# A change to a kernel

A Trainium2 kernel in raw Bass. Each change is traced through the code before it is run; then its result is given, and at the end why.

## The inputs

The reference program's inputs, by name, type and shape:

~~~text
x: float32 [8, 256, 512]
ctx_2048: float32 [8, 256, 512]
mask_BxS2_ff1: float32 [8, 256]
L0_xattn_Wq: float32 [512, 512]
L0_xattn_bq: float32 [512]
L0_xattn_Wk: float32 [512, 512]
L0_xattn_bk: float32 [512]
L0_xattn_Wv: float32 [512, 512]
L0_xattn_bv: float32 [512]
L0_xattn_Wqf: float32 [64, 32]
L0_xattn_Wkf: float32 [64, 32]
L0_xattn_Wo: float32 [512, 512]
L0_xattn_bo: float32 [512]
L0_ffn_w_gate: float32 [2048, 512]
L0_ffn_w_up: float32 [2048, 512]
L0_ffn_w_down: float32 [512, 2048]
L0_ffn_subln_weight: float32 [2048]
~~~

## The kernel

This version passes the check below. Parts that the changes do not touch are left out, as marked.

~~~python
from contextlib import ExitStack
import concourse.bass as bass
from concourse import mybir
F32 = mybir.dt.float32
F16 = mybir.dt.float16
BF16 = mybir.dt.bfloat16
I16 = mybir.dt.int16
I8 = mybir.dt.int8
ALU = mybir.AluOpType
ACT = mybir.ActivationFunctionType
AX_X = mybir.AxisListType.X
RADD = bass.bass_isa.ReduceOp.add
P = 128
B, S, H = 8, 256, 512
NH, HD, FD, FF = 16, 32, 64, 2048
T = B * S
NT = T // P
GT = 4
G = NT // GT
GN = GT * P
BPG = GN // S
TPB = S // P
KC = H // P
PAIRS = NH // 2
FK = FF // P
NC = 3 * KC
ROUND = 1.5 * 2.0 ** 23
CW = FF // 2
NCH = NC * FF // CW
CPM = NCH // 3
KVW = 2 * HD + 2
XT = 3
STATS2_AT = range(1, 7)
LARGEST2_AT, SCALE2_AT, QUANTISE2_AT, CUBES2_AT = 7, 8, (9, 10), 10
QUAD = P // HD
W_SCALE = 16.0
F_SCALE = 4.0
KV_DOWN = 2.0 ** -8
DEN_SCALE = W_SCALE * F_SCALE * 4.0
LN_EPS, SUB_EPS, CLIP_EPS, DEN_EPS = 1e-5, 1e-6, 1e-5, 1e-8
def units(text):
    return [(u[0], int(u[1:])) for u in text.split()]
TURNS = [
    units(
        "F0 F1 F2 F3 F4 F5 F6 F7 Q0 Q1 S0 S1 S2 S3 "
        "R0 R1 R2 R3 Q2 Q3 K0 V0 R4 R5 R6 R7 K1 K2 "
        "N0 N1 K3 N2 N3 N4 N5 V1 V2 W0 N6 N7 V3 "),
    units(
        "F0 F1 F2 F3 O0 F4 F5 O1 F6 F7 S0 S1 Q0 Q1 "
        "Q2 O2 R0 R1 R2 R3 K0 V0 Q3 S2 S3 K1 R4 R5 "
        "R6 R7 O3 K2 V1 N0 N1 N2 N3 N4 N5 V2 K3 V3 "
        "N6 N7 W0 "),
    units(
        "F0 F1 F2 F3 O0 O1 F4 F5 F6 F7 Q0 S0 S1 Q1 "
        "O2 S2 S3 Q2 R0 R1 R2 R3 V0 Q3 O3 R4 R5 R6 "
        "R7 K0 V1 N0 N1 K1 N2 N3 K2 N4 N5 N6 N7 K3 "
        "V2 V3 W0 "),
    units(
        "F0 F1 O0 F2 F3 F4 F5 F6 F7 Q0 S0 S1 Q1 S2 "
        "S3 Q2 Q3 R0 R1 R2 R3 R4 R5 R6 R7 O1 N0 N1 "
        "N2 N3 N4 N5 N6 N7 O2 O3 P0 P1 P2 P3 "),
]
ACT_AFTER = [
    {
        ("S", 1): (("wo",),),
        ("R", 1): (("weigh", 0),),
        ("R", 2): (("kvh",),),
        ("Q", 2): (("weigh", 1), ("weigh", 2)),
        ("K", 0): (("root1",),),
        ("R", 6): (("norm", 0),),
        ("R", 7): (("weigh", 3),),
        ("K", 1): (("norm", 1),),
        ("K", 2): (("weigh", 4),),
        ("N", 2): (("weigh", 5),),
        ("N", 3): (("norm", 2), ("weigh", 6)),
        ("V", 1): (("weigh", 7),),
        ("V", 2): (("norm", 3),),
    },
    {
        ("F", 0): (("weigh", 0),),
        ("O", 0): (("chunk", 0),),
        ("F", 5): (("chunk", 1),),
        ("O", 1): (("root1",), ("chunk", 2)),
        ("S", 0): (("chunk", 3), ("norm", 0)),
        ("Q", 1): (("weigh", 1),),
        ("O", 2): (("norm", 1),),
        ("R", 0): (("chunk", 4),),
        ("R", 1): (("norm", 2),),
        ("K", 0): (("weigh", 2),),
        ("S", 3): (("chunk", 5),),
        ("O", 3): (("weigh", 3), ("kvh",), ("weigh", 4)),
        ("N", 0): (("root2",),),
        ("N", 1): (("chunk", 6),),
        ("N", 2): (("chunk", 7),),
        ("V", 2): (("weigh", 5), ("weigh", 6)),
        ("V", 3): (("weigh", 7),),
        ("W", 0): (("norm", 3),),
    },
    {
        ("F", 3): (("chunk", 0),),
        ("O", 0): (("chunk", 1),),
        ("F", 4): (("chunk", 2), ("root1",)),
        ("S", 1): (("chunk", 3),),
        ("Q", 1): (("norm", 0),),
        ("O", 2): (("weigh", 0),),
        ("S", 2): (("chunk", 4),),
        ("R", 1): (("kvh",),),
        ("V", 0): (("weigh", 1), ("norm", 1)),
        ("Q", 3): (("chunk", 5),),
        ("R", 7): (("norm", 2),),
        ("K", 0): (("chunk", 6), ("chunk", 7)),
        ("V", 1): (("root2",), ("norm", 3)),
        ("N", 2): (("weigh", 2),),
        ("N", 4): (("weigh", 3),),
        ("N", 6): (("weigh", 4), ("weigh", 5)),
        ("N", 7): (("weigh", 6),),
        ("K", 3): (("weigh", 7),),
    },
    {
        ("S", 1): (("chunk", 0),),
        ("Q", 2): (("kvh",),),
        ("O", 1): (("chunk", 1),),
# ... lines 123 to 131 left out
DVE_AFTER = [
# ... lines 133 to 168 left out
STAGES = {
# ... lines 170 to 174 left out
    "R": "qfT: query features, transposed",
    "N": "numerators and denominators of the attention",
    "O": "output projection",
    "W": "total of a matrix's absolute raw weights, on all partitions",
}
PER = {s: sum(1 for u in TURNS[1] if u[0] == s) for s in STAGES}
def turn(o):
    found = []
    for s, i in TURNS[o]:
        stage, g = {"O": ("O", o - 1), "P": ("O", o), "K": ("K", o + 1), "V": ("V", o + 1)}.get(s, (s, o))
        found.append((stage, g, i))
    return found
def lay_out():
    bank, before, held = {}, {}, {}
# ... lines 189 to 191 left out
    for o in range(G):
        n = 0
        for u in turn(o):
            if u[0] in "NS" and u[2] % 2 == 0 and n % 8 == 7:
                n += 1
            bank[u], before[u] = n % 8, held[n % 8]
# ... lines 198 to 200 left out
BANK, BEFORE = lay_out()
class Chain:
    def __init__(self, eng, sem):
        self.eng, self.sem, self.base, self.turn, self.per, self.n = eng, sem, 0, None, 0, 0
    def start(self, turn=None, per=0, turns=1):
        self.turn, self.per, self.n, self.turns = turn, per, 0, turns
    def end(self):
        assert self.turn is None or self.n == self.per, (self.n, self.per)
        self.base += self.n * self.turns
    def __call__(self, instruction):
        self.n += 1
        instruction.then_inc(self.sem, 1)
        at = self.base + self.n
        if self.turn is not None:
            at = self.turn * self.per + at
        self.eng.wait_ge(self.sem, at)
def layer_kernel(nc, x, ctxT, maskT, wqT, wkT, wvT, woT, wqfT, wkfT, bqT, bkT, bv, bo, wffn, sublnw, out):
    with ExitStack() as top:
        def keep(name, shape, dt=F32):
            return top.enter_context(nc.sbuf_tensor(name, shape, dt))
        ps = top.enter_context(nc.psum_tensor("ps", [P, 8, 512], F32))
        xs = keep("xs", [P, NT, H])
        tern = keep("tern", [P, NC, FF], BF16)
        xq = keep("xq", [P, NT, H], I8)
        xmax = keep("xmax", [P, NT])
# ... lines 226 to 230 left out
        xqb_ok = top.enter_context(nc.semaphore("xqb_ok"))
        xqT_in = [top.enter_context(nc.semaphore(f"xqT_in_{k}")) for k in range(XT)]
        ln2 = SecondLN(keep, lambda name: top.enter_context(nc.semaphore(name)), xs, xq, xmax)
# ... lines 234 to 236 left out
def attention(nc, ps, xs, tern, area, ln2, wmean, x, ctxT, maskT, wqT, wkT, wvT, woT, wqfT, wkfT,
              bqT, bkT, bv, bo, wffn, xqb, xqT, xqb_ok, xqT_in):
    with ExitStack() as ctx:
        def sb(name, shape, dt=F32):
            return ctx.enter_context(nc.sbuf_tensor(name, shape, dt))
        def sem(name):
            return ctx.enter_context(nc.semaphore(name))
# ... lines 244 to 292 left out
        RAW = NC * FF // 2 // CW
# ... lines 294 to 337 left out
        def split_x(n):
            return o2[:, n % 2, :] if n in (2, 3) else xn2[:, n % 2, :]
        def normed(n):
            return o32[:, n - 1, :] if n in (1, 2) else xn[:, :]
        def landed(n):
            return 16 * (n // 2 + 1)
        def raw_place(m, j):
            if m == 0:
                return j, 1
            if m == 1:
                return (CPM + j // 2, 1) if j % 2 else (CPM // 2 + j // 2, 2)
            return CPM + j % 4, 2 if j >= CPM // 2 else 3
        SUM_ORDER = ((0, 1, 2, 3, 4, 5, 6, 7), (1, 3, 5, 7, 0, 2, 4, 6), (4, 5, 6, 7, 0, 1, 2, 3))
        def chunk_source(c):
            m, j = divmod(c, CPM)
            if m == 2 and j >= CPM // 2:
                return again[j - CPM // 2]
            return raw[:, raw_place(m, j)[0]]
        block = ctx.enter_context(nc.Block())
        @block.sync
        def _(sp):
# ... lines 359 to 378 left out
            def raw_chunk(m, j):
                slot = raw_place(m, j)[0]
                sp.dma_start(raw[:, slot], wffn[m * CPM + j]).then_inc(raw_in[slot], 16)
            def raw_up_odd(k):
                sp.wait_ge(w_low, 2)
                raw_chunk(1, 2 * k + 1)
            def raw_up_even(k):
                sp.wait_ge(rounded, CPM // 2 + k + 1)
                raw_chunk(1, 2 * k)
            def raw_down_late(k):
                sp.wait_ge(rounded, CPM + 2 * k + 2)
                raw_chunk(2, CPM // 2 + k)
            def raw_down_early(k):
                sp.wait_ge(weighed, 2 * CPM + k + 1)
                raw_chunk(2, k)
            def raw_down_again(k):
                if k < 2:
                    sp.wait_ge(filled["V"], G * GT)
                else:
                    sp.wait_ge(filled["Q"], G * KC)
                sp.dma_start(again[k], wffn[2 * CPM + CPM // 2 + k]).then_inc(again_in[k], 16)
            def load_x(o):
                if o < G:
                    sp.dma_start(xs[:, o * GT:(o + 1) * GT, :], x_dram[o]).then_inc(x_in[o], 16)
            def load_context(o):
                if o < G:
                    sp.wait_ge(ctx_split, o * KC)
                    sp.dma_start(ctxf, ctx_dram[o]).then_inc(ctx_in[o], 16)
            def turn_x(o, t):
                if o == G:
                    return
                n = o * GT + t
                if o > 0:
                    sp.wait_ge(filled["Q"], o * KC)
                sp.wait_ge(feat_ok, 1)
                sp.wait_ge(xn_split, n + 1)
                sp.dma_start_transpose(xT[:, :, t * P:t * P + P], split_x(n)).then_inc(xT_in[n % 2], 16)
            def turn_o(o, t):
                n = o * GT + t
                sp.wait_ge(wk_low, KC)
                if o > 0:
                    sp.wait_ge(filled["O"], (o - 1) * GT + t + 1)
                sp.wait_ge(o_split, n + 1)
                sp.dma_start_transpose(oT[:, :, t * P:t * P + P], o2[:, n % 2, :]).then_inc(oT_in[n % 2], 16)
# ... lines 423 to 481 left out
            for j in range(2):
                sp.wait_ge(xqb_ok, j + 1)
                sp.dma_start_transpose(xqT[:, j], xqb[:, j, :]).then_inc(xqT_in[j], 16)
        @block.gpsimd
        def _(pool):
            nc.gpsimd.memset(featf, 0.0).then_inc(feat_zero, 1)
            nc.gpsimd.memset(magic[:, 0:1], ROUND).then_inc(magic_ok, 1)
            nc.gpsimd.memset(magic[:, 1:2], -ROUND).then_inc(magic_ok, 1)
            nc.gpsimd.memset(zero[:, :], 0.0).then_inc(magic_ok, 1)
            nc.gpsimd.memset(ones[:, :], 1.0).then_inc(magic_ok, 1)
            nc.gpsimd.memset(kvf[:, :, :, :], 0.0).then_inc(kv_zero, 1)
            def mask_columns(o):
                if o == G:
                    return
                if o > 0:
                    pool.wait_ge(filled["S"], o * 2 * BPG)
                for m, v in ((maskh, vh), (maskl, vl)):
                    nc.gpsimd.tensor_copy(v[:, :, :, 2 * HD], m[:, o * GT:o * GT + GT].unsqueeze(2)
                                          .broadcast_to((P, GT, PAIRS))).then_inc(mask_cols, 1)
            def context_high(o):
                if o == G:
                    return
                pool.wait_ge(ctx_in[o], 16)
                pool.wait_ge(filled["K"], o * KC)
                pool.wait_ge(filled["V"], o * GT)
                pool.wait_ge(magic_ok, 3)
                nc.gpsimd.tensor_tensor(ctxh[:, 0, :], ctxf[:, 0, :], zero[:, :].broadcast_to((P, GN)), ALU.add)\
                    .then_inc(ctx_high, 1)
                for c in range(1, KC):
                    nc.gpsimd.tensor_scalar(ctxh[:, c, :], ctxf[:, c, :], 1.0, 0.0, ALU.mult, ALU.add)\
                        .then_inc(ctx_high, 1)
            def context_low(o):
                if o == G:
                    return
                for c in range(KC):
                    pool.wait_ge(ctx_high, o * KC + c + 1)
                    nc.gpsimd.tensor_tensor(ctxl[:, c, :], ctxf[:, c, :], ctxh[:, c, :], ALU.subtract)\
                        .then_inc(ctx_split, 1)
            def add_bias(o, t):
                pool.wait_ge(bo_in, 16)
                pool.wait_ge(xn_ok, o * GT + t + 1)
                xt = xs[:, o * GT + t, :]
                nc.gpsimd.tensor_tensor(xt, xt, bob[:, :], ALU.add).then_inc(xb_ok, 1)
            def x_tile(o, t):
                n = o * GT + t
                pool.wait_ge(xn_ok, n + 1)
                if n > 3:
                    pool.wait_ge(xT_in[n % 2], landed(n - 2))
                pool.wait_ge(magic_ok, 3)
                x, both = normed(n), split_x(n)
                nc.gpsimd.tensor_tensor(both[:, 0:H], x, zero[:, :].broadcast_to((P, H)), ALU.add).then_inc(xn_high, 1)
                pool.wait_ge(xn_high, n + 1)
                nc.gpsimd.tensor_tensor(both[:, H:2 * H], x, both[:, 0:H], ALU.subtract).then_inc(xn_split, 1)
            def o_tile(o, t):
                n = o * GT + t
                pool.wait_ge(drained["N"], 2 * n + 2)
                if n > 1:
                    pool.wait_ge(oT_in[n % 2], landed(n - 2))
                else:
                    pool.wait_ge(xT_in[n % 2], landed(GT - 2 + n))
                nc.gpsimd.tensor_tensor(o2[:, n % 2, 0:H], o32[:, n % 2, :], zero[:, :].broadcast_to((P, H)), ALU.add)\
                    .then_inc(o_high, 1)
                pool.wait_ge(o_high, n + 1)
                nc.gpsimd.tensor_tensor(o2[:, n % 2, H:2 * H], o32[:, n % 2, :], o2[:, n % 2, 0:H], ALU.subtract)\
                    .then_inc(o_split, 1)
            def kv_low(o):
                pool.wait_ge(kv_high, o + 1)
                nc.gpsimd.tensor_tensor(kvl[:, :], kvf[:, :], kvh[:, :], ALU.subtract).then_inc(kv_split, 1)
            for t in range(GT):
                x_tile(0, t)
            pool.wait_ge(bias_ok, 4)
            mask_columns(0)
            context_high(1)
# ... lines 555 to 609 left out
            add_bias(3, 3)
            pool.wait_ge(quantised, 2)
            for j in range(2):
                nc.gpsimd.tensor_copy(xqb[:, j, :], ln2.xq[:, j, :]).then_inc(xqb_ok, 1)
        @block.scalar
        def _(act):
# ... lines 616 to 620 left out
            def weight(n):
                act.wait_ge(w_in[n], 16)
                nc.scalar.activation(wh[n][:, :, :], wf[n], ACT.Copy, scale=W_SCALE).then_inc(w_high, 1)
            def hi(stage, count, out, in_, func, **kw):
                act.wait_ge(filled[stage], count)
                nc.scalar.activation(out, in_, func, **kw).then_inc(high[stage], 1)
            def hi_k(o, m):
                hi("K", o * KC + m + 1, qkTh[:, m, :], ps[:, BANK["K", o, m], :], ACT.Identity, bias=bqk[:, 0, m:m + 1])
            def hi_v(o, t):
                hi("V", o * GT + t + 1, vh[:, t, :, 0:2 * HD],
                   ps[:, BANK["V", o, t], :].rearrange("p (a e) -> p a e", a=PAIRS),
                   ACT.Copy, scale=masks[:, o * GT + t:o * GT + t + 1])
            def root(var, ready, to, done, count):
                act.wait_ge(ready, count)
                nc.scalar.activation(to[:, :], var[:, :], ACT.Sqrt).then_inc(done, 1)
            def normalise(o, t):
                n = o * GT + t
                act.wait_ge(rstd_ok, o + 1)
                if n > 2:
                    act.wait_ge(xn_split, n if n > GT - 1 else 1)
                nc.scalar.activation(normed(n), xs[:, n, :], ACT.Identity, bias=shift[:, t:t + 1],
                                     scale=rstd[:, t:t + 1]).then_inc(xn_ok, 1)
# ... lines 643 to 659 left out
            def weigh(m, n):
                slot, uses = raw_place(m, SUM_ORDER[m][n])
                if m == 0 and n == 0:
                    act.wait_ge(w_low, 1)
                act.wait_ge(raw_in[slot], 16 * uses)
                c = m * CPM + n
                if c > 0:
                    act.wait_ge(weighed, c)
                nc.scalar.activation(junk, raw[:, slot], ACT.Abs, accum_out=wsum[:, c:c + 1]).then_inc(weighed, 1)
# ... lines 669 to 681 left out
            def extra(o, what, at):
                if what == "kvh":
# ... lines 684 to 686 left out
                    nc.scalar.activation(kvh[:, :], kvf[:, :], ACT.Copy).then_inc(kv_high, 1)
                if what == "wo" and o == 0:
                    weight("o")
                if what == "weigh" and o < 3:
                    weigh(o, at)
                if what == "root1" and o + 1 < G:
                    root(lnv, ln_var, sd, ln_sd, o + 2)
                if what == "norm" and o + 1 < G:
                    normalise(o + 1, at)
                if what == "root2" and o > 0:
                    root(ln2.var, ln2.var_ok, ln2.sd, ln2.sd_ok, o)
                if what == "chunk" and o > 0:
                    chunk((o - 1) * CPM + at)
            for o in range(G):
                for at, (stage, g, i) in zip(TURNS[o], turn(o)):
                    if stage in "FQRKV":
# ... lines 703 to 713 left out
                        elif stage == "R":
                            act.wait_ge(filled["S"], g * 2 * BPG + (2 if i < QUAD else 4))
                            hi("R", g * PAIRS + i + 1, qf[0][:, i, :], acc, ACT.Relu)
                        elif stage == "K":
                            act.wait_ge(filled["R"], o * PAIRS + (i // 2 + 1) * QUAD)
                            hi_k(g, i)
                        elif stage == "V":
                            act.wait_ge(filled["S"], o * 2 * BPG + (2 if i < TPB else 4))
                            hi_v(g, i)
                    for what, *n in ACT_AFTER[o].get(at, ()):
                        extra(o, what, n[0] if n else None)
        @block.vector
        def _(dve):
# ... lines 727 to 733 left out
            def weight(n, count):
                dve.wait_ge(w_high, count)
                nc.vector.scalar_tensor_tensor(out=wl[n][:, :, :], in0=wf[n], scalar=W_SCALE,
                                               in1=wh[n][:, :, :], op0=ALU.mult, op1=ALU.subtract)\
                    .then_inc(w_low, 1)
            def low(stage, count, out, in0, in1, scalar, op0):
                dve.wait_ge(high[stage], count)
                nc.vector.scalar_tensor_tensor(out=out, in0=in0, scalar=scalar, in1=in1, op0=op0,
                                               op1=ALU.subtract).then_inc(drained[stage], 1)
            def low_k(o, m):
                low("K", o * KC + m + 1, qkTl[:, m, :], ps[:, BANK["K", o, m], :], qkTh[:, m, :], bqk[:, 0, m:m + 1],
                    ALU.add)
            def low_v(o, t):
                low("V", o * GT + t + 1, vl[:, t, :, 0:2 * HD],
                    ps[:, BANK["V", o, t], :].rearrange("p (a e) -> p a e", a=PAIRS),
                    vh[:, t, :, 0:2 * HD], masks[:, o * GT + t:o * GT + t + 1], ALU.mult)
            def first_stats(o):
                if o > 0:
                    dve.wait_ge(x_in[o], 16)
                for t in range(GT):
                    if o == 0:
                        dve.wait_ge(x0_in[t], 16)
                    nc.vector.bn_stats(st[:, t, :], xs[:, o * GT + t, :])
                mean_and_variance(nc, dve, link, st, mv, lnv, ln_var)
            def first_ln(o):
                dve.wait_ge(ln_sd, o + 1)
                newton(nc, link, sd, lnv, nt0, rstd)
                nc.vector.scalar_tensor_tensor(out=shift[:, :], in0=mv[:, :, 0], scalar=-1.0, in1=rstd[:, :],
                                               op0=ALU.mult, op1=ALU.mult).then_inc(rstd_ok, 1)
# ... lines 763 to 786 left out
            def sums(o, b):
# ... lines 788 to 792 left out
                kv = kvf[:, b]
                halves = [(slice(64 * s, 64 * s + 64), slice(HD * s, HD * s + HD)) for s in range(2)]
                for r, e in halves:
                    ins = nc.vector.tensor_tensor(kv[r, :, e], bvb[r], acc[r, :, 2 * HD:2 * HD + 1]
# ... lines 797 to 817 left out
            def added(o, i):
                n = o * GT + i
                dve.wait_ge(filled["O"], n + 1)
                dve.wait_ge(xb_ok, n + 1)
                nc.vector.scalar_tensor_tensor(out=xs[:, n, :], in0=ps[:, BANK["O", o, i], :], scalar=1.0 / W_SCALE,
                                               in1=xs[:, n, :], op0=ALU.mult, op1=ALU.add).then_inc(drained["O"], 1)
            def weight_scale(m):
                dve.wait_ge(filled["W"], m + 1)
                link(nc.vector.reduce_sum(wmean[:, m:m + 1], ps[:, BANK["W", m, 0], 0:CPM], AX_X))
                link(nc.vector.tensor_scalar(wmean[:, m:m + 1], wmean[:, m:m + 1], 1.0 / (H * FF), CLIP_EPS,
                                             ALU.mult, ALU.max))
                nc.vector.reciprocal(winv[:, m:m + 1], wmean[:, m:m + 1]).then_inc(winv_ok, 1)
            def extra(o, what, n):
                if what == "wo" and o == 0:
                    weight("o", 2)
                if o < G - 1:
# ... lines 834 to 846 left out
            for o in range(G):
                for at, (stage, g, i) in zip(TURNS[o], turn(o)):
                    acc = ps[:, BANK[stage, g, i], :]
                    if stage == "F":
                        t, h = divmod(i, 2)
                        parts = [k[:, t].rearrange("p (j h n) -> p j h n", j=2, h=2)[:, :, h] for k in kf]
                        low("F", g * 2 * GT + i + 1, parts[1], acc.rearrange("p (j n) -> p j n", j=2), parts[0],
                            0.0, ALU.max)
                    elif stage == "Q":
                        low("Q", g * KC + i + 1, qkTl[:, i, :], acc, qkTh[:, i, :], bqk[:, 1, i:i + 1], ALU.add)
                    elif stage == "S" and i % 2 == 1:
                        sums(g, i // 2)
                    elif stage == "R":
                        low("R", g * PAIRS + i + 1, qf[1][:, i, :], acc, qf[0][:, i, :], 0.0, ALU.max)
                    elif stage == "K":
                        low_k(g, i)
                    elif stage == "V":
                        low_v(g, i)
                    elif stage == "N" and i % 2 == 1:
                        divided(g, i // 2)
                    elif stage == "O":
# ... lines 868 to 870 left out
                    for what, *n in DVE_AFTER[o].get(at, ()):
                        extra(o, what, n[0] if n else None)
        @block.tensor
        def _(pe):
            def products(acc, pairs, first=True, last=True):
                for n, (a, b) in enumerate(pairs):
                    mm = nc.tensor.matmul(acc, a, b, start=first and n == 0, stop=last and n == len(pairs) - 1)
                return mm
            def split(a, b):
                return [(a[0], b[0]), (a[0], b[1]), (a[1], b[0])]
            def channels_first(n, src, c, m):
                return split([w[:, c, m * P:(m + 1) * P] for w in (wh[n], wl[n])], [s[:, c, :] for s in src])
            def tokens_first(n, src, c, t):
                return split([s[:, c, t * P:(t + 1) * P] for s in src], [w[:, c, :] for w in (wh[n], wl[n])])
            def bank_free(stage, o, i):
                before, group, index = BEFORE[stage, o, i]
                pe.wait_ge(winv_ok if before == "W" else drained[before], group * PER[before] + index + 1)
            def key_features(o, t):
                for h in range(2):
# ... lines 890 to 893 left out
                for c in range(KC):
                    for n, (k, f) in enumerate(terms):
                        for h in range(2):
                            rows = slice(64 * h, 64 * h + 64)
                            acc = ps[:, BANK["F", o, 2 * t + h], :].rearrange("p (j r k f) -> p j k r f", j=2, r=2, k=2)
                            mm = nc.tensor.matmul(acc[:, c // 2, c % 2], k[rows, c, t * P:(t + 1) * P],
                                                  f[rows, 0, P * h:P * h + P], start=(n == 0),
                                                  stop=(n == len(terms) - 1))
                            if n == len(terms) - 1 and c == KC - 1:
                                mm.then_inc(filled["F"], 1)
            def query_features(o, j):
# ... lines 905 to 908 left out
                for n, (f, q) in enumerate(terms):
                    for k in range(2):
                        for r in range(QUAD):
                            rows = slice(HD * r, HD * r + HD)
                            mm = nc.tensor.matmul(ps[FD * k:FD * k + FD, BANK["R", o, QUAD * j + r], :],
                                                  f[rows, 1, FD * r:FD * r + FD], q[rows, 2 * j + k, :],
                                                  start=(n == 0), stop=(n == len(terms) - 1))
                            if n == len(terms) - 1 and k == 1:
                                mm.then_inc(filled["R"], 1)
            def unit(stage, o, i):
# ... lines 919 to 931 left out
                elif stage == "Q":
                    pe.wait_ge(w_low, 1)
                    for k in range(2):
                        pe.wait_ge(xT_in[k], landed(o * GT + 2 + k))
                    mm = products(ps_bank, [x for c in range(KC) for x in channels_first("q", xTs, c, i)])
                elif stage == "V":
                    pe.wait_ge(ctx_split, (o + 1) * KC)
                    mm = products(ps_bank, [x for c in range(KC) for x in tokens_first("v", (ctxh, ctxl), c, i)])
                elif stage == "O":
                    pe.wait_ge(w_low, 2)
                    pe.wait_ge(oT_in[i % 2], landed(o * GT + i))
                    mm = products(ps_bank, [x for c in range(KC) for x in tokens_first("o", oTs, c, i)])
                elif stage == "W":
# ... lines 945 to 983 left out
def mean_and_variance(nc, dve, link, stats, means, var, ready):
    dve.drain()
    for t in range(GT):
        i = nc.vector.bn_aggr(means[:, t, :], stats[:, t, :])
    link(i)
    nc.vector.tensor_scalar(var[:, :], means[:, :, 1], LN_EPS, None, ALU.add).then_inc(ready, 1)
class SecondLN:
    def __init__(self, keep, sem, xs, xq, xmax):
        self.xs, self.xq, self.xmax = xs, xq, xmax
        self.stats = keep("ln2_stats", [P, GT, 6])
        self.means = keep("ln2_means", [P, GT, 2])
        self.var, self.sd = keep("ln2_var", [P, GT]), keep("ln2_sd", [P, GT])
        self.t, self.rstd = keep("ln2_t", [P, GT]), keep("ln2_rstd", [P, GT])
        self.ends = keep("ln2_ends", [P, 2, GT])
        self.qscale = keep("ln2_qscale", [P, GT])
        self.var_ok, self.sd_ok = sem("ln2_var_ok"), sem("ln2_sd_ok")
    def statistics(self, nc, dve, g, o, t):
        dve.drain()
        tile = self.xs[:, bass.ds(g * GT + (o * GT + t), 1), :]
        nc.vector.bn_stats(self.stats[:, t, :], tile)
        nc.vector.tensor_reduce(self.ends[:, 0, t:t + 1], tile, AX_X, ALU.max)
        nc.vector.tensor_reduce(self.ends[:, 1, t:t + 1], tile, AX_X, ALU.min)
    def statistic(self, nc, g, t, j):
        tile = self.xs[:, g * GT + t, :]
        if j == 0:
            nc.vector.bn_stats(self.stats[:, t, :], tile)
        else:
            nc.vector.tensor_reduce(self.ends[:, j - 1, t:t + 1], tile, AX_X, (ALU.max, ALU.min)[j - 1])
    def largest(self, nc, dve, link):
        ends, mean = self.ends, self.means[:, :, 0]
        mean_and_variance(nc, dve, link, self.stats, self.means, self.var, self.var_ok)
        nc.vector.tensor_tensor(ends[:, 0, :], ends[:, 0, :], mean, ALU.subtract)
        link(nc.vector.tensor_tensor(ends[:, 1, :], mean, ends[:, 1, :], ALU.subtract))
        link(nc.vector.tensor_tensor(ends[:, 0, :], ends[:, 0, :], ends[:, 1, :], ALU.max))
    def scale(self, nc, dve, link, g, o):
        ends, q = self.ends, self.qscale
        dve.wait_ge(self.sd_ok, g + (o + 1))
        newton(nc, link, self.sd, self.var, self.t, self.rstd)
        link(nc.vector.tensor_tensor(ends[:, 0, :], ends[:, 0, :], self.rstd[:, :], ALU.mult))
        nc.vector.tensor_scalar(self.xmax[:, bass.ds(g * GT + o * GT, GT)], ends[:, 0, :], CLIP_EPS, None, ALU.max)
        link(nc.vector.tensor_scalar(ends[:, 1, :], ends[:, 0, :], CLIP_EPS, None, ALU.max))
        link(nc.vector.reciprocal(q[:, :], ends[:, 1, :]))
        link(nc.vector.scalar_tensor_tensor(out=q[:, :], in0=q[:, :], scalar=127.0, in1=self.rstd[:, :],
                                            op0=ALU.mult, op1=ALU.mult))
    def quantise(self, nc, g, o, tiles):
        for t in tiles:
            at = bass.ds(g * GT + (o * GT + t), 1)
            i = nc.vector.tensor_scalar(self.xq[:, at, :], self.xs[:, at, :], self.means[:, t, 0:1],
                                        self.qscale[:, t:t + 1], ALU.subtract, ALU.mult)
        return i
def newton(nc, link, sd, var, t, rstd):
    link(nc.vector.reciprocal(rstd[:, :], sd[:, :]))
    link(nc.vector.tensor_tensor(t[:, :], rstd[:, :], rstd[:, :], ALU.mult))
    link(nc.vector.tensor_tensor(t[:, :], t[:, :], var[:, :], ALU.mult))
    link(nc.vector.tensor_scalar(t[:, :], t[:, :], -0.5, 1.5, ALU.mult, ALU.add))
    link(nc.vector.tensor_tensor(rstd[:, :], rstd[:, :], t[:, :], ALU.mult))
def ffn(nc, ps, xs, tern, xq, xqb, xqT, xqb_ok, xqT_in, xmax, ln2, wmean, sublnw, out):
    with ExitStack() as ctx:
        def sb(name, shape, dt=F32):
            return ctx.enter_context(nc.sbuf_tensor(name, shape, dt))
        def sem(name):
            return ctx.enter_context(nc.semaphore(name))
        NB = FF // 512
        PAIRED = 3
        R2 = 4
        HALF = FF // 2
        subln = sb("subln", [P, FF])
        relu = sb("relu", [P, 2, 512])
        relu2 = sb("relu2", [P, R2, 512])
        acts = sb("acts", [P, 2, FF])
        actg = sb("actg", [P, 2, FF])
        square = sb("square", [P, FF], BF16)
        aq = sb("aq", [P, 2, FF], BF16)
        aqT = sb("aqT", [P, 2, FK, P], BF16)
        res = sb("res", [P, 2, H])
        cube = sb("cube", [P, NT])
        cube2 = sb("cube2", [P, NT])
        down_scale = sb("down_scale", [P, 1])
        k3 = sb("k3", [P, 1])
        ssq, sd, top = sb("ssq", [P, NT]), sb("sdf", [P, NT]), sb("top", [P, NT])
        qs, dq = sb("qs", [P, NT]), sb("dq", [P, NT])
        amax = sb("amax", [P, NT, 2])
        mx, inv = sb("mx", [P, 1]), sb("inv", [P, 1])
        var, nt, rstd = sb("var", [P, 2]), sb("nt", [P, 2]), sb("rstdf", [P, 2])
        magic_up = sb("magic_up", [P, 1])
        eps = sb("eps", [P, 1])
        subln_in, magic_ok = sem("subln_in"), sem("magic_ok")
        G_filled, U_filled, relu_ok, relu2_ok = sem("G_filled"), sem("U_filled"), sem("relu_ok"), sem("relu2_ok")
        acts_ok, actg_ok, ssq_ok = sem("acts_ok"), sem("actg_ok"), sem("ssq_ok")
        cube_ok, sd_ok, qs_ok = sem("cube_ok"), sem("sd_ok"), sem("qs_ok")
        scaled_ok, aq_ok = sem("scaled_ok"), sem("aq_ok")
        D_filled, res_ok = sem("D_filled"), sem("res_ok")
        aqT_in = [sem(f"aqT_in_{k}") for k in range(2)]
        last_aqT_in = [sem(f"last_aqT_in_{h}") for h in range(2)]
        out_done = [sem(f"out_done_{k}") for k in range(2)]
        chain = sem("ffn_chain")
        gate_w = [tern[:, c, :] for c in range(KC)]
        up_w = [tern[:, KC + c, :] for c in range(KC)]
        down_w = tern[:, 2 * KC:3 * KC, :].rearrange("p c (k n) -> p (c k) n", n=H)
        out_dram = out.rearrange("(t p) h -> t p h", p=P)
        def gate_bank(u):
            return ps[:, 2 * (u % PAIRED), :]
        def up_bank(u):
            return ps[:, 2 * (u % PAIRED) + 1, :]
        def down_bank(s):
            return ps[:, 6 + s % 2, :]
        def landed(s, ring):
            return 16 * (s // ring + 1)
        block = ctx.enter_context(nc.Block())
        @block.sync
        def _(sp):
            sp.dma_start(subln[:, :], sublnw.rearrange("(a n) -> a n", a=1).broadcast_to((P, FF)))\
                .then_inc(subln_in, 16)
            for s in range(NT + 3):
                if s >= 3:
                    t = s - 3
                    sp.wait_ge(res_ok, t + 1)
                    sp.dma_start(out_dram[t], res[:, t % 2, :]).then_inc(out_done[t % 2], 16)
                j = s + 2
                if j < NT:
                    sp.wait_ge(xqb_ok, j + 1)
                    if j >= XT:
                        sp.wait_ge(U_filled, NB * (j - XT + 1))
                    sp.dma_start_transpose(xqT[:, j % XT], xqb[:, j % 2, :]).then_inc(xqT_in[j % XT], 16)
                if s == NT:
                    sp.wait_ge(D_filled, s - 2)
                    for h in range(2):
                        sp.wait_ge(aq_ok, s + h)
                        sp.dma_start_transpose(aqT[:, (s - 1) % 2, FK // 2 * h:FK // 2 * h + FK // 2],
                                               aq[:, (s - 1) % 2, HALF * h:HALF * h + HALF])\
                            .then_inc(last_aqT_in[h], 16)
                elif 1 <= s < NT:
                    sp.wait_ge(aq_ok, s)
                    if s >= 3:
                        sp.wait_ge(D_filled, s - 2)
                    sp.dma_start_transpose(aqT[:, (s - 1) % 2], aq[:, (s - 1) % 2, :])\
                        .then_inc(aqT_in[(s - 1) % 2], 16)
            for k in range(2):
                sp.wait_ge(out_done[k], 16 * NT // 2)
        @block.gpsimd
        def _(pool):
            nc.gpsimd.memset(magic_up[:, :], ROUND).then_inc(magic_ok, 1)
            nc.gpsimd.memset(eps[:, :], SUB_EPS).then_inc(magic_ok, 1)
            for s in range(NT):
                j = s + 2
                if j < NT:
                    pool.wait_ge(xqT_in[s % XT], landed(s, XT))
                    nc.gpsimd.tensor_copy(xqb[:, j % 2, :], xq[:, j, :]).then_inc(xqb_ok, 1)
                if s == 0:
                    pool.wait_ge(subln_in, 16)
                if s > 1:
                    pool.wait_ge(aq_ok, s - 1)
                for c in range(NB):
                    q = slice(512 * c, 512 * c + 512)
                    pool.wait_ge(acts_ok, NB * s + c + 1)
                    nc.gpsimd.tensor_tensor(actg[:, s % 2, q], acts[:, s % 2, q], subln[:, q], ALU.mult)\
                        .then_inc(actg_ok, 1)
        @block.scalar
        def _(act):
            def quarter(s, c):
                u = NB * s + c
                act.wait_ge(G_filled, u + 1)
                if u >= 2:
                    act.wait_ge(relu2_ok, u - 1)
                nc.scalar.activation(relu[:, u % 2, :], gate_bank(u), ACT.Relu).then_inc(relu_ok, 1)
                act.wait_ge(relu_ok, u + 1)
                if u >= R2:
                    act.wait_ge(acts_ok, u - R2 + 1)
                nc.scalar.activation(relu2[:, u % R2, :], relu[:, u % 2, :], ACT.Square).then_inc(relu2_ok, 1)
            def squares(s):
                act.wait_ge(acts_ok, NB * s + NB)
                if s > 0:
                    act.wait_ge(ssq_ok, s)
                nc.scalar.activation(square[:, :], acts[:, s % 2, :], ACT.Square, accum_out=ssq[:, s:s + 1])\
                    .then_inc(ssq_ok, 1)
            def root(s):
                act.wait_ge(magic_ok, 2)
                act.wait_ge(cube_ok, 1 if s < NT - GT else 2)
                act.wait_ge(ssq_ok, s + 1)
                nc.scalar.activation(sd[:, s:s + 1], ssq[:, s:s + 1], ACT.Sqrt, bias=eps[:, :],
                                     scale=cube2[:, s:s + 1]).then_inc(sd_ok, 1)
            def scaled(s):
                act.wait_ge(qs_ok, s + 1)
                width = FF if s < NT - 1 else HALF
                for at in range(0, FF, width):
                    part = actg[:, s % 2, at:at + width]
                    nc.scalar.activation(part, part, ACT.Identity, bias=magic_up[:, :], scale=qs[:, s:s + 1])\
                        .then_inc(scaled_ok, 1)
            for s in range(NT + 1):
                if s < NT:
                    quarter(s, 0)
                if s > 0:
                    squares(s - 1)
                    root(s - 1)
                if s < NT:
                    quarter(s, 1)
                    quarter(s, 2)
                if s > 0:
                    scaled(s - 1)
                if s < NT:
                    quarter(s, 3)
                if s == LARGEST2_AT:
                    act.wait_ge(ln2.var_ok, G)
                    nc.scalar.activation(ln2.sd[:, :], ln2.var[:, :], ACT.Sqrt).then_inc(ln2.sd_ok, 1)
        @block.vector
        def _(dve):
            link = Chain(dve, chain)
            link.start()
            def cubes(c):
                link(nc.vector.tensor_tensor(cube[:, c], xmax[:, c], xmax[:, c], ALU.mult))
                link(nc.vector.tensor_tensor(cube[:, c], cube[:, c], xmax[:, c], ALU.mult))
                link(nc.vector.tensor_scalar(cube[:, c], cube[:, c], k3[:, 0:1], None, ALU.mult))
                link(nc.vector.tensor_tensor(cube2[:, c], cube[:, c], cube[:, c], ALU.mult))
                i = nc.vector.tensor_scalar(cube2[:, c], cube2[:, c], 1.0 / FF, None, ALU.mult)
                i.then_inc(cube_ok, 1)
            link(nc.vector.tensor_tensor(k3[:, :], wmean[:, 0:1], wmean[:, 0:1], ALU.mult))
            link(nc.vector.tensor_scalar(k3[:, :], k3[:, :], wmean[:, 1:2], 127.0 ** -3, ALU.mult, ALU.mult))
            nc.vector.tensor_scalar(down_scale[:, :], wmean[:, 2:3], 1.0 / 127.0, None, ALU.mult)
            cubes(slice(0, NT - GT))
            def multiply(s, c):
                u = NB * s + c
                dve.wait_ge(relu2_ok, u + 1)
                dve.wait_ge(U_filled, u + 1)
                nc.vector.tensor_tensor(acts[:, s % 2, 512 * c:512 * c + 512], relu2[:, u % R2, :],
                                        up_bank(u), ALU.mult).then_inc(acts_ok, 1)
            def largest(s, h):
                dve.wait_ge(actg_ok, NB * s + 2 * h + 2)
                return nc.vector.tensor_reduce(amax[:, s, h:h + 1],
                                               actg[:, s % 2, HALF * h:HALF * h + HALF], AX_X,
                                               ALU.max, apply_absolute_value=True)
            def quantiser(s):
                col = slice(s, s + 1)
                link(largest(s, 1))
                link(nc.vector.scalar_tensor_tensor(out=mx[:, :], in0=amax[:, s, 0:1], scalar=amax[:, s, 1:2],
                                                    in1=cube[:, col], op0=ALU.max, op1=ALU.mult))
                dve.wait_ge(sd_ok, s + 1)
                link(nc.vector.scalar_tensor_tensor(out=top[:, col], in0=sd[:, col], scalar=CLIP_EPS,
                                                    in1=mx[:, :], op0=ALU.mult, op1=ALU.max))
                link(nc.vector.reciprocal(inv[:, :], top[:, col]))
                nc.vector.tensor_scalar(qs[:, col], inv[:, :], 127.0, cube[:, col], ALU.mult, ALU.mult)\
                    .then_inc(qs_ok, 1)
            def result_scales(pair):
                link(nc.vector.tensor_tensor(var[:, :], ssq[:, pair], cube2[:, pair], ALU.mult))
                link(nc.vector.tensor_scalar(var[:, :], var[:, :], SUB_EPS, None, ALU.add))
                newton(nc, link, sd[:, pair], var, nt, rstd)
                link(nc.vector.scalar_tensor_tensor(out=dq[:, pair], in0=rstd[:, :], scalar=down_scale[:, 0:1],
                                                    in1=top[:, pair], op0=ALU.mult, op1=ALU.mult))
            def whole(s):
                if s > 1:
                    dve.wait_ge(aqT_in[s % 2], landed(s - 2, 2))
                width = FF if s < NT - 1 else HALF
                for h in range(FF // width):
                    dve.wait_ge(scaled_ok, s + h + 1)
                    part = slice(width * h, width * h + width)
                    nc.vector.tensor_scalar(aq[:, s % 2, part], actg[:, s % 2, part], ROUND, None, ALU.subtract)\
                        .then_inc(aq_ok, 1)
            def result(s):
                dve.wait_ge(D_filled, s + 1)
                if s > 1:
                    dve.wait_ge(out_done[s % 2], landed(s - 2, 2))
                nc.vector.scalar_tensor_tensor(out=res[:, s % 2, :], in0=down_bank(s), scalar=dq[:, s:s + 1],
                                               in1=xs[:, s, :], op0=ALU.mult, op1=ALU.add).then_inc(res_ok, 1)
            def last_group(s):
                if s in STATS2_AT:
                    for n in (2 * STATS2_AT.index(s), 2 * STATS2_AT.index(s) + 1):
                        ln2.statistic(nc, G - 1, *divmod(n, 3))
                if s == LARGEST2_AT:
                    ln2.largest(nc, dve, link)
                if s == SCALE2_AT:
                    ln2.scale(nc, dve, link, 0, G - 1)
                if s in QUANTISE2_AT:
                    half = 2 * QUANTISE2_AT.index(s)
                    link(ln2.quantise(nc, 0, G - 1, (half, half + 1)))
                if s == CUBES2_AT:
                    cubes(slice(NT - GT, NT))
            dve.drain()
            for s in range(NT + 3):
                if s < NT:
                    multiply(s, 0)
                if 1 <= s <= NT:
                    quantiser(s - 1)
                if s == NT:
                    whole(s - 1)
                if s >= 3:
                    result(s - 3)
                last_group(s)
                if s < NT:
                    multiply(s, 1)
                    multiply(s, 2)
                if s in range(2, NT + 1, 2):
                    result_scales(slice(s - 2, s))
                if 1 <= s < NT:
                    whole(s - 1)
                if s < NT:
                    multiply(s, 3)
                    largest(s, 0)
            link.end()
        @block.tensor
        def _(pe):
            def gate_up(s, c):
                u = NB * s + c
                pe.wait_ge(xqT_in[s % XT], landed(s, XT))
                for weights, acc, free, fill in ((gate_w, gate_bank(u), relu_ok, G_filled),
                                                 (up_w, up_bank(u), acts_ok, U_filled)):
                    if u >= PAIRED:
                        pe.wait_ge(free, u - PAIRED + 1)
                    for k in range(KC):
                        mm = nc.tensor.matmul(acc, xqT[:, s % XT, k, :], weights[k][:, 512 * c:512 * c + 512],
                                              start=(k == 0), stop=(k == KC - 1))
                    mm.then_inc(fill, 1)
            def down(s):
                if s < NT - 1:
                    pe.wait_ge(aqT_in[s % 2], landed(s, 2))
                if s >= 2:
                    pe.wait_ge(res_ok, s - 1)
                for k in range(FK):
                    if s == NT - 1 and k % (FK // 2) == 0:
                        pe.wait_ge(last_aqT_in[k // (FK // 2)], 16)
                    mm = nc.tensor.matmul(down_bank(s), aqT[:, s % 2, k, :], down_w[:, k, :],
                                          start=(k == 0), stop=(k == FK - 1))
                mm.then_inc(D_filled, 1)
            for s in range(NT + 2):
                if s < NT:
                    for c in range(NB):
                        gate_up(s, c)
                if s >= 2:
                    down(s - 2)
def kernel(**inputs):
    import numpy as np
    import concourse.bacc as bacc
    from concourse.bass_utils import run_bass_kernel_spmd
    a = {k.removeprefix("L0_xattn_").removeprefix("L0_ffn_"): np.asarray(v) for k, v in inputs.items()}
    def cols(v):
        return np.ascontiguousarray(v.reshape(-1, P).T)
    def blocks(w):
        return w.reshape(KC, P, FF // CW, CW).transpose(0, 2, 1, 3).reshape(CPM, P, CW)
    def paired(w):
        return w.reshape(2, 2, QUAD, HD, -1).transpose(0, 2, 1, 3, 4).reshape(H, -1)
    down = a["w_down"].T.reshape(KC, FK // KC, P, H).transpose(0, 2, 1, 3).reshape(KC * P, FF)
    arrays = {
        "x": a["x"].reshape(T, H),
        "ctxT": a["ctx_2048"].reshape(T, H).T,
        "maskT": cols(a["mask_BxS2_ff1"].reshape(T)),
        "wqT": a["Wq"].T, "wkT": a["Wk"].T, "wvT": paired(a["Wv"]).T, "woT": paired(a["Wo"].T),
        "wqfT": a["Wqf"].T, "wkfT": a["Wkf"].T,
        "bqT": cols(a["bq"]), "bkT": cols(a["bk"]), "bv": paired(a["bv"]).reshape(H), "bo": a["bo"],
        "wffn": np.concatenate([blocks(a["w_gate"].T), blocks(a["w_up"].T), blocks(down)]),
        "sublnw": a["subln_weight"],
    }
    arrays = {k: np.ascontiguousarray(v) for k, v in arrays.items()}
    nc = bacc.Bacc("TRN2", target_bir_lowering=False, num_devices=1, dynamic_dma_scratch_size=1024)
    aps = {k: nc.dram_tensor(f"in_{k}", v.shape, F32, kind="ExternalInput").ap() for k, v in arrays.items()}
    out = nc.dram_tensor("out", (T, H), F32, kind="ExternalOutput").ap()
    layer_kernel(nc, out=out, **aps)
    r = run_bass_kernel_spmd(nc, [{f"in_{k}": v for k, v in arrays.items()}], core_ids=[0])
    return r.results[0]["out"].reshape(B, S, H)
~~~

## The check

Each version is built for the chip and then run in the instruction-level simulator with its race detector on. The run must end, and the outputs must be finite and agree with the reference within bounds. A version can fail by a data race, a semaphore race, a deadlock, NaN or inf, wrong values, a read of memory that it has not written, or a refusal by the build. The simulator fills memory that was never written with NaN and refuses most reads of bytes that still belong to an earlier tile.

## Change 1, to the kernel above

~~~diff
--- before.py
+++ after.py
@@ -4,6 +4,7 @@
 F32 = mybir.dt.float32
 F16 = mybir.dt.float16
 BF16 = mybir.dt.bfloat16
+I16 = mybir.dt.int16
 I16 = mybir.dt.int16
 I8 = mybir.dt.int8
 ALU = mybir.AluOpType
@@ -1124,6 +1125,12 @@
         def _(pool):
             nc.gpsimd.memset(magic_up[:, :], ROUND).then_inc(magic_ok, 1)
             nc.gpsimd.memset(eps[:, :], SUB_EPS).then_inc(magic_ok, 1)
+            def whole(s):
+                pool.wait_ge(scaled_ok, s + 1)
+                if s > 1:
+                    pool.wait_ge(aqT_in[s % 2], landed(s - 2, 2))
+                low = actg[:, s % 2, :].bitcast(I16).rearrange("p (n k) -> p n k", k=2)[:, :, 0]
+                nc.gpsimd.tensor_copy(aq[:, s % 2, :], low).then_inc(aq_ok, 1)
             for s in range(NT):
                 j = s + 2
                 if j < NT:
@@ -1138,6 +1145,8 @@
                     pool.wait_ge(acts_ok, NB * s + c + 1)
                     nc.gpsimd.tensor_tensor(actg[:, s % 2, q], acts[:, s % 2, q], subln[:, q], ALU.mult)\
                         .then_inc(actg_ok, 1)
+                    if c == 1 and s > 0:
+                        whole(s - 1)
         @block.scalar
         def _(act):
             def quarter(s, c):
@@ -1228,13 +1237,12 @@
                 newton(nc, link, sd[:, pair], var, nt, rstd)
                 link(nc.vector.scalar_tensor_tensor(out=dq[:, pair], in0=rstd[:, :], scalar=down_scale[:, 0:1],
                                                     in1=top[:, pair], op0=ALU.mult, op1=ALU.mult))
-            def whole(s):
-                if s > 1:
-                    dve.wait_ge(aqT_in[s % 2], landed(s - 2, 2))
-                width = FF if s < NT - 1 else HALF
-                for h in range(FF // width):
+            def whole_last():
+                s = NT - 1
+                dve.wait_ge(aqT_in[s % 2], landed(s - 2, 2))
+                for h in range(2):
                     dve.wait_ge(scaled_ok, s + h + 1)
-                    part = slice(width * h, width * h + width)
+                    part = slice(HALF * h, HALF * h + HALF)
                     nc.vector.tensor_scalar(aq[:, s % 2, part], actg[:, s % 2, part], ROUND, None, ALU.subtract)\
                         .then_inc(aq_ok, 1)
             def result(s):
@@ -1263,7 +1271,7 @@
                 if 1 <= s <= NT:
                     quantiser(s - 1)
                 if s == NT:
-                    whole(s - 1)
+                    whole_last()
                 if s >= 3:
                     result(s - 3)
                 last_group(s)
@@ -1272,8 +1280,6 @@
                     multiply(s, 2)
                 if s in range(2, NT + 1, 2):
                     result_scales(slice(s - 2, s))
-                if 1 <= s < NT:
-                    whole(s - 1)
                 if s < NT:
                     multiply(s, 3)
                     largest(s, 0)
~~~

### Trace

1. Hunks in order.
 - Import hunk: a second `I16 = mybir.dt.int16`, same value.
 - Pool block: new `whole(s)` waits `scaled_ok` and `aqT_in`, reads `actg` as int16, writes `aq`, increments `aq_ok`.
 - Pool loop: `if c == 1 and s > 0: whole(s - 1)`, between the products of columns 1 and 2.
 - Vector block: `whole` becomes `whole_last`, tile 15 only, two halves of 1024.
 - Call at `s == NT` renamed; the call for `1 <= s < NT` removed.

2. Operand. `actg[:, s % 2, :]` is [128, 2048] F32, 8192 contiguous bytes per partition. Bitcast to I16 it is 4096 elements; the rearrange gives [128, 2048, 2], and `[:, :, 0]` leaves 2048 elements at a 4-byte step. The output `aq[:, s % 2, :]` is 2048 BF16. The counts agree. Both operands are in SBUF, start on element boundaries and take their partitions from dim 0. The Trainium skill's rule that GpSimd cannot touch PSUM is not engaged. `tensor_copy` with an integer input and BF16 output already occurs on this queue for `xqb`.

3. Do the low halves hold the right number? `scaled` writes `qs * actg + ROUND`, and ROUND is 12582912 = 0x4B400000. Values near it lie in [2^23, 2^24), spacing 1. For n = 5 the bits are 0x4B400005, low half 5. For n = -1 they are 0x4B3FFFFF, low half 0xFFFF = -1. For 127 they are 0x4B40007F. Index 0 is the low half in byte order. All |n| up to 127 fit int16 and are exact in BF16. This equals the former subtraction of ROUND.

4. First trips. Pool s=0 makes products 1 to 4 and calls nothing. At s=1, the `aq_ok` wait is skipped (`s > 1` false); products of columns 0 and 1 go into `actg` slot 1; `whole(0)` waits `scaled_ok >= 1`, reads slot 0, writes `aq` slot 0, and `aq_ok` becomes 1. At s=2 `pool.wait_ge(aq_ok, s - 1)` asks 1 before slot 0 is overwritten. That guards the read by `whole(0)`. In general iteration s asks s-1, supplied by `whole(s-2)` in iteration s-1, so the queue never waits for its own later work.

5. Is `actg` of tile s-1 final when read? `scaled_ok >= s` comes from the single full-width activation for every tile below 15 (`width = FF if s < NT - 1`). That activation follows `qs_ok`, which follows both `largest` reads of the tile. The in-place write is therefore after the vector reads, and the new read after the write.

6. `aq` reuse. `whole(s)` for s > 1 waits `aqT_in[s % 2] >= landed(s - 2, 2)`. For s=2: slot 0, value 16, transpose of tile 0. For s=9: slot 1, landed(7)=64, the fourth transpose on that semaphore. The skill's DMA page says that only the full count shows all data landed and that two in-flight DMAs sharing one semaphore break this. Transpose of tile 9 is issued only after `aq_ok >= 10`, hence after the wait for 64, so the two never overlap.

7. Can the new wait close a cycle? Take s=5. Pool, after product (5,1), waits `scaled_ok >= 5`. Scalar reaches `scaled(4)` after quarters 0, 1, 2 of tile 5 and needs `qs_ok >= 5`. Quarter (5,2), u=22, needs `acts_ok >= 19`, `relu2_ok >= 21` and `G_filled >= 23`; its tensor predecessors need `relu_ok >= 20` and, for up of u=21, `acts_ok >= 19`. Vector `quantiser(4)` follows `multiply(5,0)` and needs `actg_ok >= 20`, all of pool iteration 4, plus `sd_ok >= 5`, which scalar gives before quarter 1. None of these needs pool products (5,2) or (5,3).

8. Product (5,1) itself needs `multiply(5,1)`, after `result(2)` on vector. That needs `D_filled >= 3`, so `down(2)` in tensor trip 4, so the transpose issued at sync s=3 after `aq_ok >= 3`, from pool iteration 3. That is earlier work. Sync at s=5 needs `res_ok >= 3`, `xqb_ok >= 8` (start of pool iteration 5), `U_filled >= 20`, `aq_ok >= 5` (mid iteration 5), `D_filled >= 3`. No cycle appears.

9. Last trip. Pool s=15 calls `whole(14)`, bringing `aq_ok` to 15. Vector at s=16 runs `whole_last` and brings it to 16 and 17. Sync waits 15 at s=15, then 16 and 17 at s=16. `whole_last` waits `aqT_in[1] >= 112`, the seventh transfer on slot 1 (tile 13), issued at sync s=14 after `aq_ok >= 14`; pool iteration 14 supplies that. No deadlock.

10. Two engines now increment `aq_ok`. Could a vector increment meet sync's wait for 15 before `whole(14)` finishes? `whole_last` needs `scaled_ok >= 16`, which needs `qs_ok >= 16`, and `quantiser(15)` needs `actg_ok >= 64`, posted by product (15,3), behind `whole(14)` on the pool. The skill's GPSIMD page warns that consecutive Pool instructions are no barrier between cores, yet each core does its share of N before N+1, and an instruction completes only when all eight cores have. So completion of (15,3) covers `whole(14)`. The increments are ordered.

11. The same warning for same-queue hazards: product (s+1,c) overwrites slot `actg` read by `whole(s-1)`, on the same partitions, and `aq_ok` is waited on too. It is closed twice.

12. Waits removed from vector: `scaled_ok` for tiles 0 to 14 and `aqT_in` for tiles 2 to 14. Did anything lean on them? `multiply(s+2,0)` overwrites `acts`, but follows `quantiser(s)` with `actg_ok >= 4s+4` and `sd_ok >= s+1`, covering the pool and `squares` reads. `result` has its own `D_filled` and `out_done` waits; `result_scales` reads `sd` and `ssq` after `sd_ok`.

13. `xq` tiles 12 and 13, quantised on vector at s=9, are read by pool from s=10, after `acts_ok >= 40` from `multiply(9,3)`. Tiles 14 and 15 are quantised at s=10 and read from pool s=12. Both orders are untouched.

14. Weighing. No fault survives. The riskiest new access is the strided int16 read of `actg` by pool, closed by `pool.wait_ge(scaled_ok, s + 1)`; next is the shared `aq_ok`, closed by `dve.wait_ge(actg_ok, NB * s + 2 * h + 2)` ahead of the last scale. The remaining doubt is how strictly the race detector views two incrementing engines. The forecast is a pass.

Verdict before the run: it passes the check (chance of passing: 85 in 100).

### Result

The version passed the check. It also gave the right result on a Trainium2 chip.

## Why change 1 passed

A near version failed with a data race:

~~~text
RaceCondition: Single-core race (core 0)
WRITE(actg) without proper synchronization with prior op READ(actg) which is Pool instruction #140, but this WRITE is only synchronized with Pool instructions through #139.
Prior Instruction I-4697 :  PL TensorCopy wait:S[scaled_ok]>=1 out=[dt.bfloat16@aq_set:[[4096, 128], [1, 2048]]] in=[dt.int16@actg_set:[[8192, 128], [2, 2048]]]  update:S[aq_ok]++1
Current Instruction I-4705 :  PL TensorTensor wait:S[acts_ok]>=9 out=[dt.float32@actg_set:[[4096, 128], [1, 512]]] in=[dt.float32@acts_set:[[4096, 128], [1, 512]], dt.float32@subln_set:[[2048, 128], [1, 512]]] op=AluOpType.mult  update:S[actg_ok]++1
~~~

From that version to this one:

~~~diff
--- before.py
+++ after.py
@@ -1139,4 +1139,6 @@
                 if s == 0:
                     pool.wait_ge(subln_in, 16)
+                if s > 1:
+                    pool.wait_ge(aq_ok, s - 1)
                 for c in range(NB):
                     q = slice(512 * c, 512 * c + 512)
~~~

The change puts the reader of an `actg` slot on the Pool queue, which also writes the next tile's products there. `whole(0)` runs in Pool trip 1 and reads slot 0; product (2,0) overwrites slot 0 in trip 2. What orders them is `if s > 1: pool.wait_ge(aq_ok, s - 1)`: at s=2 it asks 1, the increment `whole(0)` posts on completion. In general trip s asks s-1, posted by `whole(s - 2)` in trip s-1, so the wait never depends on later Pool work.

The near version lacks those two lines. Its message names the pair: I-4697, the TensorCopy waiting `scaled_ok>=1`, and I-4705, the TensorTensor waiting `acts_ok>=9`. It calls the write synchronized only through #139, while the read is #140. Likely #139 is product (1,1): `acts_ok` 9 comes from `multiply(2, 0)`, behind `largest(1, 0)`, which waits `actg_ok` 6.

The deciding rule, which the message shows for this pair: an earlier read on the same Pool queue needs a completion wait or an explicit drain before its bytes are overwritten. In the passing kernel the same two lines ordered the Vector engine's `whole` before the Pool write; here they serve a Pool pair.

The value holds too: near ROUND the low 16 bits are the rounded integer, and `scaled_ok` orders the read after the activation. The chip run also gave the right result.

The trace in hindsight. The forecast was right. Step 4 decided it: it quotes `pool.wait_ge(aq_ok, s - 1)`, and its recount holds (trip 2 asks 1, trip s asks s-1). Step 11 is false in "It is closed twice": being on the same queue and partitions closed nothing in the near version, so for product (2,0) the `aq_ok` wait is the one closure. Step 14 names the strided read as riskiest and leaves out the overwrite that the near version failed on. Its doubt about two engines incrementing `aq_ok` is settled for the detector by the pass. Step 10's claim that completion of (15,3) covers `whole(14)` is an inference from the GPSIMD page that no message tests. Only step 2's remark that the `xqb` copy has a BF16 output rests on left-out lines: the declaration of `xqb` is not printed.

To carry over. When a read of a ring buffer moves onto the Pool queue that also refills the ring, check that the refill waits, directly or through another engine, for something that shows the read complete, or that an explicit drain stands between, and that such a wait never depends on later Pool work; queue order and matching partitions do not stand in for it.
